# A change to a kernel

A Trainium2 kernel in raw Bass. Each change is traced through the code before it is run; then its result is given, and at the end why.

## The inputs

The reference program's inputs, by name, type and shape:

~~~text
x: float32 [6250, 512]
src: int32 [100000]
dst: int32 [100000]
L0_gnn_W1: float32 [512, 256]
L0_gnn_b1: float32 [256]
L0_gnn_W2: float32 [256, 512]
L0_gnn_b2: float32 [512]
L0_mix_kqv_w: float32 [512, 1536]
L0_mix_kqv_b: float32 [1536]
L0_mix_proj_w: float32 [512, 512]
L0_mix_proj_b: float32 [512]
L0_mix_n1_g: float32 [512]
L0_mix_n1_b: float32 [512]
L0_mix_n2_g: float32 [512]
L0_mix_n2_b: float32 [512]
L0_mix_mlp_w1: float32 [512, 512]
L0_mix_mlp_b1: float32 [512]
L0_mix_mlp_w2: float32 [512, 512]
L0_mix_mlp_b2: float32 [512]
L0_mix_w: float32 [256, 512]
L0_ffn_fc1_w: float32 [256, 512]
L0_ffn_fc1_b: float32 [256]
L0_ffn_fc2_w: float32 [256, 256]
L0_ffn_fc2_b: float32 [256]
~~~

## The kernel

This version passes the check below. Parts that the changes do not touch are left out, as marked.

~~~python
from contextlib import ExitStack
import numpy as np
import concourse.bass as bass
from concourse import mybir
F32, F32R, F16, BF16, I32 = (mybir.dt.float32, mybir.dt.float32r, mybir.dt.float16, mybir.dt.bfloat16,
                              mybir.dt.int32)
ALU, ACT = mybir.AluOpType, mybir.ActivationFunctionType
N, D, E = 6250, 512, 100000
P, NT = 125, 50
STEPS = NT // 2
HID, M, HL = 256, 256, 256
KC, KH = D // 128, HID // 128
# ... lines 13 to 19 stand in the diff
DST_BITS, SRC_BITS = 13, 13
KEY_BASE, BLANK_TILE = 1024, 60
# ... lines 22 to 27 left out
assert PAIRS % BP == 0 and EDGE_ROWS * EDGE_COLS == E
SORT = [(level, bit) for level in range(1, 18) for bit in reversed(range(level))]
# ... lines 30 to 35 left out
def sort_schedule(per_step):
    at, chunks = PRESORT, []
    while at < len(SORT):
        end = at + 1
        while end < len(SORT) and end - at < per_step and not turned(end):
            end += 1
        chunks.append((at, end))
        at = end
    return chunks
SORT_PARTS = sort_schedule(4)
SORTED = (len(SORT_PARTS) + 1) // 2
assert SORTED <= STEPS - 4
# ... lines 48 to 62 stand in the diff
TURN, SECOND, BETWEEN, THIRD, LAG = pair_counts()
LAST = STEPS + LAG
MORE_SLOTS = STEPS + 3 - LAG
SLOT = [u % 3 if u < MORE_SLOTS else (3 + u - MORE_SLOTS) % 7 for u in range(STEPS)]
USE = [SLOT[:u].count(SLOT[u]) for u in range(STEPS)]
IN_BANKS = STEPS - LAG + 1
EARLY = 2 * (STEPS - 2)
assert MORE_SLOTS >= 4 and IN_BANKS >= 1
# ... lines 71 to 79 left out
def build_program(nc, d):
    ctx = ExitStack()
    with ctx:
# ... lines 83 to 87 left out
        def sem(name):
            counters.append(new_sem(name))
            return counters[-1]
        def ev(name):
            if name not in events:
                events[name] = new_sem("ev_" + name)
            return events[name]
        ACC = sb("acc", NT * RW)
        STEP_WORDS, CONST_WORDS = 12736 + 2 * D, 6600
        EDGE_WORDS, LATE_WORDS, ATT_WORDS, RAW_AT = 2560, 7176, 10240, 10240 - RAW_WORDS
        with ExitStack() as shared:
            WEIGHTS, STEP, CONST = (shared.enter_context(nc.sbuf_tensor("sb_" + name, [128, words], F32)) for name, words in (
# ... lines 100 to 107 left out
        EDGE = WEIGHTS[:, LATE_WORDS:LATE_WORDS + EDGE_WORDS]
        ATT = WEIGHTS[:, LATE_WORDS + EDGE_WORDS:]
        def carver(region):
            at = [0]
            def take(*shape, dt=F32):
                n = int(np.prod(shape))
                words = n if dt in (F32, I32) else (n + 1) // 2
                v = region[:, at[0]:at[0] + words]
                at[0] += (words + 7) // 8 * 8
                assert at[0] <= region.shape[1] + 7, (at[0], region.shape)
                if dt is not F32:
                    v = v.bitcast(dt)
                    if dt is F16:
                        v = v[:, 0:n]
                if len(shape) == 2:
                    v = v.rearrange("p (a b) -> p a b", b=shape[1])
                elif len(shape) == 3:
                    v = v.rearrange("p (a b c) -> p a b c", b=shape[1], c=shape[2])
                return v
            return take
        words_of = lambda v: v.rearrange("p a b -> p (a b)")
        acc = ACC[:, :].rearrange("p (t f) -> p t f", f=RW)
        w1_grams = [W1_PARTS[:, h * UW:(h + 1) * UW] for h in (0, 1)]
        w1_rows = W1_PARTS[:, 2 * UW:2 * UW + 2 * KC * (HID + M)].rearrange("p (h c n) -> p h c n", h=2, c=KC)
# ... lines 132 to 135 left out
        raw_q = ATT[:, RAW_AT:]
        gram_q, fold_q, v_raw = raw_q[:, U_AT:F_AT], by_chunk(raw_q[:, F_AT:V_AT]), by_chunk(raw_q[:, V_AT:])
# ... lines 138 to 144 stand in the diff
        r_bits, up_bits, back_bits = (at_start(HID, dt=I32) for _ in range(3))
        at_start(3440)
        gnn1_raw = at_start(KC, HID)
# ... lines 148 to 156 stand in the diff
        slots = in_groups(2 * RING * RW)
        ring = slots.rearrange("p (s w) -> p s w", w=RW)
        ring_h = slots.bitcast(F16).rearrange("p (s w) -> p s w", w=2 * RW)
        HIGH, LOW_AND_ONE, ONE = slice(0, HID), slice(HID, 2 * HID + 1), slice(2 * HID, 2 * HID + 1)
        late = carver(ATT)
        mlp2_w, gnn2_w, fc1e, fc2_w = late(KC, D), late(KH, D), late(2, HL), late(2, HL)
# ... lines 163 to 175 stand in the diff
        b1_bc, bv_bc, bvp_bc, mb2_bc, b2_bc, fb2_bc = (
            const(HID), const(D), const(D), const(D), const(D), const(HL))
# ... lines 178 to 180 left out
        ones = const(128)
        neg_half, pos_half, neg_one, var4 = const(2), const(2), const(2), const(2, 2)
        eps_c = const(2)
# ... lines 184 to 196 stand in the diff
        s1_ = carver(STEP)
        s1_(2, KC, 2 * P)
# ... lines 199 to 205 left out
        rt, stat_junk, proj_w = s1_(2, HID), s1_(2, D), s1_(KC, D)
# ... lines 207 to 230 left out
        bank = [ctx.enter_context(nc.psum_tensor(f"bank{i}", [128, 512], F32)) for i in range(6)]
        BA, BB, BC, BD, BE, BF = bank
        turn_bank = ctx.enter_context(nc.psum_tensor("turn_bank", [128, COLS], F32))
        BG, BH = turn_bank[:, 0:512], turn_bank[:, 512:1024]
# ... lines 235 to 260 left out
        gathered = [new_sem(f"gathered{k}") for k in range(RING)]
# ... lines 262 to 266 left out
        (h_rows, tr, h_t, feat, feat_c, r_up, r_ok, kadd, hk_mm, qn, qt, qtc,
         y_mm, y_read, zadd, z_ok, m_mm, hits, g_mm, g_add, x_high) = (sem(n) for n in (
# ... lines 269 to 292 left out
        def _(sp):
# ... lines 294 to 302 left out
            sp.dma_start(dst_i[0:P], d["dst"].rearrange("(p j) -> p j", p=P)).then_inc(e_in, 16)
            for c in counters:
                sp.sem_inc(c, 1)
            sp.sem_inc(ev("counters_set"), 1)
            load_xt(passes[0])
# ... lines 308 to 314 stand in the diff
                sp.dma_start(t[:], s, allow_slow_non_contiguous=True).then_inc(rows_in, 16)
            table_v = rows(table)
# ... lines 317 to 329 left out
            def load_x2(t):
                sp.dma_start(x2[t.b][0:P], x_d[:, t.u * 2:t.u * 2 + 2, :]).then_inc(x2_ld[t.b], 16)
            sp.wait_ge(ev("rows_listed"), 1)
# ... lines 333 to 337 left out
            def load_yd(j, s):
                sp.wait_ge(y_st[s], 16 * (j + 1) + 1)
                sp.dma_start(y3[s][0:P], rows(y_d)[:, bass.ds(j * 4 + 2 * s, 2), :]).then_inc(y_ld[s], 16)
# ... lines 341 to 357 left out
            def load_xd(j, s):
                sp.dma_start(x3[0:P, s], x_d[:, bass.ds(j * 4 + 2 * s, 2), :]).then_inc(x3_ld[s], 16)
# ... lines 360 to 413 left out
            for k in range(7):
                sp.wait_ge(o_st[k], 16 * SLOT.count(k) + 1)
        @block.gpsimd
        def _(pool):
            blank = float(np.array((KEY_BASE + BLANK_TILE) << (SRC_BITS + 7) | 127 << DST_BITS, np.int32).view(np.float32))
            def loads(done, pairs):
                for t, s in pairs:
                    pool.dma_start(t, s, allow_slow_non_contiguous=True).then_inc(done, 16)
# ... lines 422 to 440 left out
            def row_scales(t):
                cols = slice(t.u * 2, t.u * 2 + 2)
# ... lines 443 to 448 left out
                pool.tensor_tensor(s12[0:P, cols], var4[0:P, 1], neg_half[0:P, :], ALU.pow).then_inc(scaled, 1)
                pool.wait_ge(scaled, t.u + 2)
            def low_halves(t):
                pool.wait_ge(r_high, t.u + 2)
                high, low = parted_h[t.b][0:P, :, 0:HID], parted_h[t.b][0:P, :, HID:2 * HID]
                pool.tensor_tensor(low, acc[0:P, t.u * 2:t.u * 2 + 2, 0:HID], high, ALU.subtract).then_inc(r_low, 1)
            for t in each_step(1):
# ... lines 456 to 458 left out
                if t.u == SORTED:
                    pool.wait_ge(ev("within"), 1)
                    pool.dma_start(iota_g, d["c_iota_g"]).then_inc(iota_in, 16)
# ... lines 462 to 464 left out
            pool.wait_ge(ev("rows_listed"), 1)
            issued = [0]
            def gathers(end):
                for n in range(issued[0], min(end, PAIRS)):
# ... lines 469 to 475 stand in the diff
                            in_offset=bass.IndirectOffsetOnAxis(ap=row_of[:, n, h:h + 1], axis=0)
                            ).then_inc(gathered[n % RING], 16)
                issued[0] = max(issued[0], min(end, PAIRS))
# ... lines 479 to 482 left out
            for v in range(LAST):
                gathers(TURN + sum(SECOND) + BETWEEN + sum(THIRD[:v]) + RING)
# ... lines 485 to 488 left out
        def _(pe):
# ... lines 490 to 527 left out
            bias_rows(BG, BH, vb_k, wt_k, kqb[:, 0:KC]).then_inc(made("k_grams")[0], 1)
# ... lines 529 to 534 left out
            fold(BE, qt_raw, wt, (0, 1)).then_inc(made("q_folds")[0], 1)
            def q_and_v(u):
                if u == 0:
                    first_grams((BG, BH), qt_raw).then_inc(made("q_grams")[0], 1)
                elif u == 1:
                    pe.wait_ge(*made("q_grams_kept"))
                    last_gram(BG, qt_raw)
                    bias_rows(BG, BH, vb_q, wt, kqb[:, KC:2 * KC]).then_inc(made("q_rest")[0], 1)
# ... lines 543 to 551 left out
            def product(bk, t, m, rhs):
                for c in range(KC):
                    high, low = (v[:, t.b, c, m * P:(m + 1) * P].bitcast(F32R) for v in (xh, xl))
# ... lines 555 to 558 left out
            def gram_product(bk, t, m, grams):
                odd = lambda v: v.rearrange("p (b i) -> p b i", i=128)
                outs = (bk[0:P, :], bk[0:P, 128:128 + M], bk[0:P, 256:256 + M], odd(bk[0:P, :])[:, 1::2, :])
                for c in range(KC):
                    at, n = (0, D) if c == 0 else (D + (c - 1) * M, M)
                    first, second = (v[:, at:at + n].bitcast(F32R) if c < 3 else odd(v[:, at:at + n].bitcast(F32R)) for v in grams)
                    high, low = (v[:, t.b, c, m * P:(m + 1) * P].bitcast(F32R) for v in (xh, xl))
# ... lines 566 to 574 left out
            def k_products(t, m):
# ... lines 576 to 578 left out
                gram_product((BA, BE)[m], t, m, w1_grams).then_inc(k_mm, 1)
# ... lines 580 to 582 left out
            def turn_keys(i):
                pe.wait_ge(sort_ok, sort_ops(i) + 1)
                for b in range(8):
                    mm = pe.transpose(turn_bank[:, b * 128:(b + 1) * 128], keys[i % 2][:, b * 128:(b + 1) * 128], ident[:, :])
                mm.then_inc(sort_tr, 1)
            def turn_for(part):
                if part < len(SORT_PARTS) and turned(SORT_PARTS[part][0]):
                    turn_keys(SORT_PARTS[part][0])
# ... lines 591 to 609 stand in the diff
                    pe.wait_ge(*made("q_folds_kept"))
                k_products(t, 1)
# ... lines 612 to 639 left out
            def q_product(t, m):
# ... lines 641 to 643 left out
                gram_product((BA, BG)[m], t, m, w2_grams).then_inc(k_mm, 1)
# ... lines 645 to 648 left out
            def groups(count):
                for n in range(group_at[0], group_at[0] + count):
# ... lines 651 to 666 stand in the diff
                pe.wait_ge(rows_in, 5 * 16 + 1)
                for c in range(KC):
# ... lines 669 to 672 left out
            def phase2(t, last):
                banks, counts = (BC, BD), spread(SECOND[t.u], 8)
                for m in (0, 1):
# ... lines 676 to 678 left out
                    for c in range(KC):
                        high, low = (v[:, t.b, c, m * P:(m + 1) * P].bitcast(F32R) for v in (xh, xl))
# ... lines 681 to 738 left out
            groups(TURN - TURN // 2)
# ... lines 740 to 742 left out
            def transposes(t):
                pe.wait_ge(h_rows, t.g + 2)
                pe.wait_ge(h_t, t.g * 2 + 1)
                for bk, cs in ((BF, (0, 1)), (BG, (2, 3))):
                    for i, c in enumerate(cs):
                        for m in (0, 1):
# ... lines 749 to 755 stand in the diff
                if i == 1:
                    pe.wait_ge(dl, max(1, t.u - LAG + 1))
                for c in (2 * i, 2 * i + 1):
                    for k in range(KC):
# ... lines 760 to 772 stand in the diff
                pe.wait_ge(ev_fc, 33)
                for i in range(2):
# ... lines 775 to 779 left out
            def acc_transposes(t):
                if t.u <= IN_BANKS:
                    pe.wait_ge(h_t, min(2 * STEPS, (t.u + LAG) * 2) + 1)
# ... lines 783 to 789 stand in the diff
                                          acc[0:P, t.u * 2 + m, c * 128:(c + 1) * 128], ident[0:P, 0:P])
                mm.then_inc(a_tr, 1)
            def w2_products(t):
                pe.wait_ge(a_t, t.u + 2)
                for m in (0, 1):
                    for c in range(KH):
                        mm = pe.matmul((BF, BG)[m][0:P, :], accT[:, c, m * P:(m + 1) * P], gnn2_w[:, c, :],
# ... lines 797 to 843 left out
            transposes(steps[0])
            groups(BETWEEN)
# ... lines 846 to 857 stand in the diff
                    if 0 <= b + 1:
# ... lines 859 to 868 stand in the diff
                    if a == 2:
# ... lines 870 to 884 stand in the diff
                    more = b + 2 < STEPS
                    if a == STEPS:
                        for m in (0, 1):
                            x1_opened(steps[b + 1], m)
                        x1_products(steps[b + 1])
                    ll_transposes(steps[b])
# ... lines 891 to 906 stand in the diff
            act.wait_ge(ev("consts"), 1)
            def stats(t):
                act.wait_ge(x_ld[t.b], t.loads * 16 + 17)
                act.wait_ge(st_sq, t.u + 1)
                for i in (0, 1):
                    act.activation(stat_junk[0:P, i], x_in[0:P, t.b, i], ACT.Copy,
                                   accum_out=sum_x[0:P, bass.ds(t.u * 2 + i, 1)]).then_inc(st_sum, 1)
                act.wait_ge(st_sum, t.u * 2 + 3)
                act.activation(nmean[0:P, bass.ds(t.u * 2, 2)], sum_x[0:P, bass.ds(t.u * 2, 2)], ACT.Copy,
# ... lines 916 to 921 left out
            def copy_hT(t, dst):
                for i, bk in ((0, BF), (1, BG)):
                    act.wait_ge(tr, t.g * 2 + i + 2)
                    act.copy(dst[:, t.s, 2 * i:2 * i + 2, :].rearrange("p a b -> p (a b)"), bk[:, 0:500]).then_inc(h_t, 1)
# ... lines 926 to 940 left out
            def kept(done, copies):
                for out, src, scale in copies:
                    mm = act.activation(out, src, ACT.Copy, scale=scale)
                mm.then_inc(made(done)[0], 1)
# ... lines 945 to 963 left out
            for t in each_step(1):
# ... lines 965 to 974 left out
                act.activation(acc[0:P, t.u * 2:t.u * 2 + 2, 0:HID], rt[0:P], ACT.Relu).then_inc(r_ok, 1)
                act.wait_ge(r_st[t.b], 16 * (t.u // 2) + 1)
                act.activation(parted_h[t.b][0:P, :, 0:HID], rt[0:P], ACT.Relu).then_inc(r_high, 1)
# ... lines 978 to 983 left out
            act.wait_ge(ev("rows_listed"), 1)
            act.copy(w2_halves[0][:, 0:V_AT].bitcast(F32R), raw_q[:, 0:V_AT]).then_inc(ev("q_high"), 1)
            def roots(first, end, even, odd, done):
                act.wait_ge(y_ok[0], even + 1)
                act.wait_ge(y_ok[1], odd + 1)
                act.activation(tmp_a[0:P, first:end], mv[0:P, first:end, 1], ACT.Sqrt, bias=eps_c[0:P, 1:2]).then_inc(ev(done), 1)
# ... lines 990 to 1077 left out
        def _(dve):
            dve.wait_ge(ev("counters_set"), 1)
            n_self = [0]
            def seq(inst):
                n_self[0] += 1
                inst.then_inc(dve_self, 1)
                dve.wait_ge(dve_self, n_self[0] + 1)
            def ts(out, in0, a, op0, b=None, op1=ALU.bypass):
                seq(dve.tensor_scalar(out, in0, a, b, op0, op1))
# ... lines 1087 to 1092 left out
            dve.drain().then_inc(ev("consts"), 1)
# ... lines 1094 to 1151 left out
            sorted_keys = keys[len(SORT) % 2]
# ... lines 1153 to 1156 left out
            def low_parts(t):
                dve.wait_ge(x_high, t.n + 2)
                dve.tensor_tensor(xl[:, t.b].bitcast(F32R), xt[:, t.b], xh[:, t.b], ALU.subtract).then_inc(split, 1)
            def gained(name, kt, weights, vb, b_cols, dots, sums):
# ... lines 1161 to 1176 left out
                dve.drain().then_inc(made(name)[0], 1)
# ... lines 1178 to 1183 left out
            dve.drain().then_inc(made("n1_columns")[0], 1)
# ... lines 1185 to 1187 left out
            dve.drain().then_inc(made("gnn1_squares")[0], 1)
# ... lines 1189 to 1199 left out
            dve.drain().then_inc(made("r_scales")[0], 1)
# ... lines 1201 to 1205 left out
            dve.drain().then_inc(made("r_down")[0], 1)
# ... lines 1207 to 1212 left out
            dve.drain().then_inc(made("gnn1_split")[0], 1)
# ... lines 1214 to 1228 left out
            dve.drain().then_inc(made("k_split")[0], 1)
            sort_stages(0, PRESORT)
            def q_and_v(u):
                if u == 1:
                    dve.wait_ge(*made("q_rest_kept"))
                    row_bias(bqw_bc, BG, BH, half_q)
                    dve.drain().then_inc(made("q_row")[0], 1)
                elif u == 2:
# ... lines 1237 to 1243 left out
                    dve.drain().then_inc(made("v_centred")[0], 1)
# ... lines 1245 to 1256 left out
            def kqw_rows(t, m, bk, row, ready):
                dve.wait_ge(w_mm, t.g * 2 + ready + 1)
                dve.wait_ge(ex, t.g * 2 + 1)
                dve.scalar_tensor_tensor(out=kw[0:P, m], in0=bk, scalar=s12[0:P, t.u * 2 + m:t.u * 2 + m + 1],
                                         in1=row[0:P, :], op0=ALU.mult, op1=ALU.add).then_inc(w_ok, 1)
            def square_sums(t, m, bk, x_rows):
                dve.wait_ge(k_mm, t.g * 2 + m + 2)
                dve.wait_ge(ex, t.g * 2 + 1)
                dve.scalar_tensor_tensor(out=kk[0:P, m], in0=bk[0:P, :], scalar=s12_sq[0:P, t.u * 2 + m:t.u * 2 + m + 1],
                                         in1=x_rows[0:P, m], op0=ALU.mult, op1=ALU.mult,
                                         accum_out=hsq[0:P, m:m + 1]).then_inc(sq, 1)
            own1 = Chain(dve_own[0], 1)
# ... lines 1269 to 1284 stand in the diff
                    seq(dve.tensor_tensor(end_g[0:NT, :], BG[0:NT, 0:1], after_tile[0:NT, :], ALU.add))
                    dve.wait_ge(iota_in, 16)
# ... lines 1287 to 1310 stand in the diff
            for t in each_step(1):
                own1.start(t)
                if t.u == 0:
                    seq(dve.memset(kps[0:P], 0.0))
# ... lines 1315 to 1317 left out
                for m in (0, 1):
                    square_sums(t, m, (BA, BE)[m], x_in[:, t.b])
                    kqw_rows(t, m, (BB, BF)[m][0:P, HID:HID + M], bkw_bc, m + 1)
                    dve.wait_ge(r_high, t.u + 1)
                    dve.scalar_tensor_tensor(out=rt[0:P, m], in0=(BB, BF)[m][0:P, 0:HID], scalar=s1[0:P, t.u * 2 + m:t.u * 2 + m + 1],
                                             in1=b1_bc[0:P, :], op0=ALU.mult, op1=ALU.add).then_inc(r_up, 1)
# ... lines 1324 to 1326 left out
                dve.tensor_tensor(kps[0:P], kps[0:P], kp[0:P], ALU.add).then_inc(kadd, 1)
# ... lines 1328 to 1330 left out
                if t.u == STEPS - 2:
                    dve.wait_ge(ev("v_high"), 1)
                    seq(dve.tensor_tensor(w2_values[1].bitcast(F32R), v_raw, w2_values[0], ALU.subtract))
# ... lines 1334 to 1358 stand in the diff
            one_hots(0)
            one_hots(1)
# ... lines 1361 to 1365 left out
            dve.drain().then_inc(ev("hk"), 1)
            add_groups(TURN // 2)
            dve.wait_ge(ev("q_high"), 1)
            seq(dve.tensor_tensor(w2_halves[1][:, 0:V_AT].bitcast(F32R), raw_q[:, 0:V_AT], w2_halves[0][:, 0:V_AT], ALU.subtract))
            dve.drain().then_inc(ev("q_split"), 1)
# ... lines 1371 to 1391 left out
            dve.drain().then_inc(ev("kptv"), 1)
# ... lines 1393 to 1396 left out
            dve.drain().then_inc(ev("pmat"), 1)
            add_groups(TURN - TURN // 2)
            def scales(first, end, needs, done):
                dve.wait_ge(ev(needs), 1)
                cols = slice(first, end)
                seq(dve.reciprocal(s1[0:P, cols], tmp_a[0:P, cols]))
                dve.scalar_tensor_tensor(out=nm12[0:P, cols], in0=mv[0:P, cols, 0], scalar=-1.0, in1=s1[0:P, cols],
                                         op0=ALU.mult, op1=ALU.mult).then_inc(ev(done), 1)
            def mlp_gains():
# ... lines 1406 to 1409 left out
                dve.drain().then_inc(ev("m1b_ok"), 1)
            def phase2(t, more, last):
                counts = spread(SECOND[t.u], 8)
# ... lines 1413 to 1438 left out
                for m, bk in enumerate((BC, BD)):
                    dve.wait_ge(y_mm, t.u * 2 + m + 2)
                    dve.scalar_tensor_tensor(out=y_out[0:P, t.s, m], in0=bk[0:P, :], scalar=s12[0:P, bass.ds(t.u * 2 + m, 1)],
                                             in1=bvp_bc[0:P, :], op0=ALU.mult, op1=ALU.add).then_inc(y_read, 1)
# ... lines 1443 to 1451 left out
            def late_weights():
# ... lines 1453 to 1457 left out
                dve.drain().then_inc(ev("w2_scaled"), 1)
            dve.wait_ge(rows_in, 6 * 16 + 1)
            def skip_rows(t):
# ... lines 1461 to 1463 left out
                dve.tensor_tensor(z3[0:P, t.s], x3[0:P, t.s], y3[t.s][0:P], ALU.add).then_inc(zadd, 1)
                dve.wait_ge(zadd, t.u + 2)
                own3(dve.tensor_tensor(z3[0:P, t.s], z3[0:P, t.s], mb2_bc[0:P, :].unsqueeze(1).to_broadcast([P, 2, D]),
                                       ALU.add))
            def z_rows(t):
                own3.wait()
                dve.wait_ge(m_mm, t.u + 2)
                for m, bk in ((0, BC), (1, BD)):
                    mm = dve.tensor_tensor(z3[0:P, t.s, m], z3[0:P, t.s, m], bk[0:P, :], ALU.add)
# ... lines 1473 to 1479 stand in the diff
                                                  in1=z[0:P, m], op0=ALU.mult, op1=ALU.add)
                mm.then_inc(with_b2, 1)
            def x1_rows(t):
# ... lines 1483 to 1499 left out
                dve.tensor_scalar(ve[0:P, t.s], mv4[0:P, t.s, :, 1], EPS1, None, ALU.add).then_inc(var_ok, 1)
            def ll_rows(t):
# ... lines 1502 to 1512 left out
                cols = t4[0:P].rearrange("p (c m) -> p c m", m=2)
                dve.wait_ge(ll_tr, t.u + 1)
                dve.scalar_tensor_tensor(out=ll[0:P], in0=cols[:, :, 0], scalar=nms[0:P, t.s:t.s + 1], in1=cols[:, :, 1],
                                         op0=ALU.add, op1=ALU.add).then_inc(llr, 1)
# ... lines 1517 to 1520 left out
            def out_rows(t):
                dve.wait_ge(f2, t.u + 2)
                dve.wait_ge(o_ok, t.u + 1)
                dve.scalar_tensor_tensor(out=dlt[0:P], in0=BB[0:P, 0:HL], scalar=0.5, in1=quarter[0:P, t.s],
                                         op0=ALU.mult, op1=ALU.add).then_inc(dl, 1)
                dve.wait_ge(dl, t.u + 2)
                dve.wait_ge(xu, t.u + 2)
                for m in (0, 1):
                    o = z_of(t)[0:P, m].rearrange("p (c m) -> p c m", m=2)
                    mm = dve.tensor_tensor(o, o, dlt[0:P].unsqueeze(2).to_broadcast([P, HL, 2]), ALU.add)
                mm.then_inc(o_ok, 1)
# ... lines 1532 to 1538 stand in the diff
                    late_weights()
                if a < STEPS:
# ... lines 1541 to 1556 stand in the diff
                        add_b2(steps[b + 2])
                    if b + 1 < STEPS:
# ... lines 1559 to 1571 stand in the diff
    "L0_mix_proj_b": (D,), "L0_mix_n1_g": (D,), "L0_mix_n1_b": (D,), "L0_mix_n2_g": (D,), "L0_mix_n2_b": (D,),
    "L0_mix_mlp_w1": (D, D), "L0_mix_mlp_b1": (D,), "L0_mix_mlp_w2": (D, D), "L0_mix_mlp_b2": (D,),
    "L0_ffn_fc1_b": (HL,), "L0_ffn_fc2_b": (HL,),
}
def shape_constants():
# ... lines 1577 to 1584 stand in the diff
    at = np.linspace(0.0, 1.0, D, dtype=np.float32) * np.float32(D // 2 - 1)
    low = np.clip(np.floor(at).astype(np.int32), 0, D // 2 - 2)
    w = at - low.astype(np.float32)
    interp = np.zeros((D, D // 2), np.float32)
    interp[np.arange(D), low] = np.float32(1) - w
    interp[np.arange(D), low + 1] += w
    c["interp"] = interp
    return {"c_" + name: np.ascontiguousarray(v) for name, v in c.items()}
# ... lines 1593 to 1610 left out
~~~

## The check

Each version is built for the chip and then run in the instruction-level simulator with its race detector on. The run must end, and the outputs must be finite and agree with the reference within bounds. A version can fail by a data race, a semaphore race, a deadlock, NaN or inf, wrong values, a read of memory that it has not written, or a refusal by the build. The simulator fills memory that was never written with NaN and refuses most reads of bytes that still belong to an earlier tile.

## Change 1, to the kernel above

~~~diff
--- before.py
+++ after.py
@@ -13,7 +13,9 @@
 RW = HID + 1
 EDGE_ROWS, EDGE_COLS = P, E // P
 COLS = 1024
-PAIRS = E // 256 + NT
+BLOCKS = E // 128
+GROUPS = BLOCKS + NT
+PAIRS = (GROUPS + 1) // 2
 BP = 4
 BATCHES = PAIRS // BP
 RING = 3 * BP
@@ -48,15 +50,16 @@
 def pair_counts():
     turn, second, between = 8, [8] * STEPS, 8
     start, third, lag = turn + sum(second) + between, [], 1
-    while start + sum(third) < PAIRS - NT + 2:
-        third.append(min(8, PAIRS - NT + 2 - start - sum(third)))
+    needed = lambda u: (BLOCKS + 2 * u + 3) // 2
+    while start + sum(third) < needed(0):
+        third.append(min(8, needed(0) - start - sum(third)))
     lag = len(third) + 1
     while start + sum(third) < PAIRS:
-        third.append(min(8 if len(third) < STEPS else 4, PAIRS - start - sum(third)))
+        third.append(min(8, PAIRS - start - sum(third)))
     third += [0] * (STEPS + lag - len(third))
     done = lambda v: start + sum(third[:v])
     assert done(len(third)) == PAIRS
-    assert all(done(lag + u - 1) >= PAIRS - NT + 2 * u + 2 for u in range(STEPS))
+    assert all(done(lag + u - 1) >= min(PAIRS, needed(u)) for u in range(STEPS))
     return turn, second, between, third, lag
 def spread(count, parts):
     return [count * (i + 1) // parts - count * i // parts for i in range(parts)]
@@ -138,7 +141,7 @@
         raw_a = carver(ATT[:, 0:RAW_AT])
         kt_raw, wt, wt_k, vb_q, vb4 = raw_a(KC, D), raw_a(KC, M), raw_a(KC, M), raw_a(KC, 128), raw_a(KC, 128)
         raw_a(D)
-        s12_sq = raw_a(NT)
+        s12_sq, iota_p = raw_a(NT), raw_a(P)
         vg4 = words_of(wt_k)[:, 0:D].rearrange("p (c n) -> p c n", c=KC)
         at_start = carver(ACC)
         w1_sq, r_norm, r_scale, r_back = at_start(KC, HID), at_start(HID), at_start(HID), at_start(HID)
@@ -148,9 +151,9 @@
         src_i, dst_i, src_row = at_start(EDGE_COLS, dt=I32), at_start(EDGE_COLS, dt=I32), at_start(EDGE_COLS)
         lane_row, src_key = at_start(EDGE_COLS), at_start(EDGE_COLS, dt=I32)
         at_turn = carver(ATT[:, 0:V_AT])
-        pick, tile_at = at_turn(4, PAIRS), at_turn(PAIRS)
+        pick, tile_at = at_turn(8, PAIRS, dt=F16), at_turn(2 * PAIRS, dt=F16)
         x2 = [ATT[:, RAW_WORDS:RAW_WORDS + 2 * D], STEP[:, STEP_WORDS - 2 * D:]]
-        src_f, dst_f = x2
+        src_parts, dst_parts = ([v[:, i * D:(i + 1) * D].bitcast(F16) for i in (0, 1)] for v in x2)
         x2 = [v.rearrange("p (a b) -> p a b", b=D) for v in x2]
         in_groups = carver(LATE)
         hit = [in_groups(2 * BP, P, dt=F16), in_groups(2 * BP, P, dt=F16)]
@@ -163,13 +166,12 @@
         hT3, z_first, accT, t4 = late(2, KC, 2 * P), [late(2, D) for _ in range(3)], late(KH, 2 * P), late(D)
         edge = carver(EDGE)
         keys = [edge(COLS), edge(COLS)]
-        last_bits, last_tile, within, iota_p = edge(4, dt=I32), edge(4), edge(4, NT), edge(P)
+        last_bits, last_tile, within = edge(8, dt=I32), edge(8), edge(8, NT)
         in_edge = carver(EDGE)
-        iota_g, past = in_edge(PAIRS), in_edge(PAIRS, dt=F16)
+        iota_g, past, pair_off = in_edge(2 * PAIRS), in_edge(2 * PAIRS, dt=F16), in_edge(2 * PAIRS, dt=I32)
+        row_of, pair_at, lanes_at = iota_g.bitcast(I32).rearrange("p (n h) -> p n h", h=2), past, in_edge(PAIRS)
         key_bits = carver(EDGE)(COLS, dt=I32)
         pair_at = iota_g
-        in_edge = carver(EDGE)
-        row_of, lane_of = in_edge(PAIRS, 2, dt=I32), in_edge(PAIRS, 2, dt=F16)
         const = carver(CONST)
         ident = const(128)
         pmat = const(KH, D)
@@ -184,13 +186,13 @@
         n1g, n1b, n2g, n2b = const(KC), const(KC), const(KC), const(KC)
         kqb, m1b, f1b, mean_w = const(2 * KC), const(KC), const(2), const(128)
         iota_h, r_down = const(P, dt=F16), const(2)
-        pair_off = const(PAIRS, dt=I32)
+        lane_of = [lanes_at, const(PAIRS)]
         sum_x, nmean, ssq = const(NT), const(NT), const(NT)
         s1, s12, sinv12, nm12, tmp_a, tmp_b = (const(NT) for _ in range(6))
         mv = const(NT, 2)
         stat6 = const(2, 6)
         ones_h = const(128, dt=F16)
-        after_tile, end_g, part4 = const(1), const(1), const(4)
+        after_tile, end_g, part8 = const(1), const(1), const(8)
         ks_bc = const(M)
         zero_row = const(M)
         mvs, tiny, quiet, pool_tiny = const(2, 2), const(1), const(2), const(2)
@@ -308,7 +310,7 @@
             load_rows(passes[0])
             load_xt(passes[1])
             load_rows(passes[1])
-            for t, s in ((ident, "ident"), (iota_p, "iota_p"), (after_tile, "after_tile"), (part4, "part4")):
+            for t, s in ((ident, "ident"), (iota_p, "iota_p"), (after_tile, "after_tile"), (part8, "part8")):
                 sp.dma_start(t[:, :], d["c_" + s]).then_inc(c_in, 16)
             for t, s in ((fb2_bc, d["L0_ffn_fc2_b"].partition_broadcast(128)), (n2g, col(d["L0_mix_n2_g"])),
                          (n2b, col(d["L0_mix_n2_b"])), (m1b, col(d["L0_mix_mlp_b1"])), (f1b, col(d["L0_ffn_fc1_b"]))):
@@ -469,7 +471,7 @@
                     if n == 0:
                         pool.wait_ge(w_mm, STEPS * 2 + 1)
                     if n >= RING:
-                        pool.wait_ge(g_mm, n - RING + 2)
+                        pool.wait_ge(g_mm, 2 * (n - RING) + 3)
                     for h in (0, 1):
                         pool.indirect_dma_start(
                             out=ring[:, n % RING * 2 + h, 0:HID], out_offset=None, in_=table,
@@ -591,19 +593,22 @@
             def sort_part(u):
                 if u == SORTED + 1:
                     pe.wait_ge(ev("within"), 1)
-                    for q in range(4):
-                        mm = pe.matmul(BG[0:NT, 0:1], within[:, q, :], ones[:, 0:1], start=q == 0, stop=q == 3)
+                    for q in range(8):
+                        mm = pe.matmul(BG[0:NT, 0:1], within[:, q, :], ones[:, 0:1], start=q == 0, stop=q == 7)
                     mm.then_inc(ev("pe_ends"), 1)
                 elif u == SORTED + 2:
                     pe.wait_ge(ev("past"), 1)
-                    pe.matmul(BH[:, 0:PAIRS], ones_h[0:NT, :], past[0:NT, :], start=True, stop=True).then_inc(ev("pe_tiles"), 1)
+                    for i, bk in ((0, BG), (1, BH)):
+                        mm = pe.matmul(bk[:, 0:PAIRS], ones_h[0:NT, :], past[0:NT, i * PAIRS:(i + 1) * PAIRS], start=True, stop=True)
+                    mm.then_inc(ev("pe_tiles"), 1)
                 elif u in (SORTED + 3, SORTED + 4):
-                    values, needs, done = ((dst_f, "picks", "pe_rows"), (src_f, "rows_read", "pe_lanes"))[u - SORTED - 3]
+                    needs, done = (("picks", "pe_rows"), ("rows_read", "pe_lanes"))[u - SORTED - 3]
                     pe.wait_ge(ev(needs), 1)
-                    for h, bk in enumerate((BG, BH)):
-                        for q in range(4):
-                            mm = pe.matmul(bk[:, 0:PAIRS], values[:, q * 256 + h * 128:q * 256 + (h + 1) * 128], pick[:, q, :],
-                                           start=q == 0, stop=q == 3)
+                    for bk, parts in ((BG, dst_parts), (BH, src_parts)):
+                        for q in range(8):
+                            for i, part in enumerate(parts):
+                                mm = pe.matmul(bk[:, 0:PAIRS], part[:, q * 128:(q + 1) * 128], pick[:, q, :],
+                                               start=q + i == 0, stop=q + i == 8)
                     mm.then_inc(ev(done), 1)
             def phase1(t, last):
                 if t.u == 0:
@@ -651,16 +656,12 @@
                     if n % BP == 0:
                         pe.wait_ge(hits, n // BP + 2)
                     pe.wait_ge(gathered[n % RING], 32 * (n // RING + 1))
-                    if n >= 2:
-                        pe.wait_ge(g_add, n)
                     for h in (0, 1):
-                        bk, one_hot, row = (BE, BH)[n % 2], hit[n // BP % 2][:, n % BP * 2 + h, :], ring_h[:, n % RING * 2 + h]
-                        if h == 0:
-                            pe.matmul(bk[0:P, 0:RW], one_hot, row[:, LOW_AND_ONE], start=True, stop=False)
-                        mm = pe.matmul(bk[0:P, 0:HID], one_hot, row[:, HIGH], start=False, stop=False)
-                        if h == 1:
-                            mm = pe.matmul(bk[0:P, 0:RW], one_hot, row[:, LOW_AND_ONE], start=False, stop=True)
-                    mm.then_inc(g_mm, 1)
+                        if n > 0:
+                            pe.wait_ge(g_add, 2 * n + h)
+                        bk, one_hot, row = (BE, BH)[h], hit[n // BP % 2][:, n % BP * 2 + h, :], ring_h[:, n % RING * 2 + h]
+                        pe.matmul(bk[0:P, 0:RW], one_hot, row[:, LOW_AND_ONE], start=True, stop=False)
+                        pe.matmul(bk[0:P, 0:HID], one_hot, row[:, HIGH], start=False, stop=True).then_inc(g_mm, 1)
                 group_at[0] += count
             def mlp_bias():
                 pe.wait_ge(w1_in, 16)
@@ -749,7 +750,7 @@
                             last = pe.transpose(bk[:, i * 250 + m * P:i * 250 + m * P + P],
                                                 h3[0:P, m, c * 128:(c + 1) * 128], ident[0:P, 0:P])
                     last.then_inc(tr, 1)
-            def features(t, i):
+            def features(t, i, between):
                 bk = (BA, BB)[i]
                 pe.wait_ge(h_t, t.g * 2 + 3)
                 pe.wait_ge(feat_c, t.g * 2 + i + 1)
@@ -760,13 +761,17 @@
                         last = pe.matmul(bk[:, (c % 2) * 250:(c % 2) * 250 + 2 * P],
                                          mlp1_w[:, k, c * 128:(c + 1) * 128], hT3[:, t.s, k, :],
                                          start=k == 0, stop=k == KC - 1)
+                    if c == 2 * i:
+                        groups(between)
                 last.then_inc(feat, 1)
-            def mlp2(t, i):
+            def mlp2(t, i, between):
                 pe.wait_ge(feat_c, t.u * 2 + i + 2)
                 for m in (0, 1):
                     for k in (2 * i, 2 * i + 1):
                         mm = pe.matmul((BC, BD)[m][0:P, :], gT3[:, k, m * P:(m + 1) * P], mlp2_w[:, k, :],
                                        start=k == 0, stop=k == KC - 1)
+                    if m == 0:
+                        groups(between)
                 if i == 1:
                     mm.then_inc(m_mm, 1)
             def tail_weights():
@@ -783,7 +788,7 @@
                     pe.wait_ge(x1_ok, t.u + 1)
                 else:
                     pe.wait_ge(dl, t.u - 1)
-                pe.wait_ge(g_add, PAIRS - NT + 2 * t.u + 2 + 1)
+                pe.wait_ge(g_add, BLOCKS + 2 * t.u + 2 + 1)
                 for c in range(KH):
                     for m in (0, 1):
                         mm = pe.transpose(sums_bank(t)[:, c * 250 + m * P:c * 250 + (m + 1) * P],
@@ -846,12 +851,12 @@
             pe.wait_ge(y_read, 2 * STEPS + 1)
             for v in range(LAST):
                 a, b = v, v - LAG
-                counts = spread(THIRD[v], 4)
+                counts = spread(THIRD[v], 8)
                 if a < STEPS:
                     if 0 <= b + 1:
                         acc_transposes(steps[b + 1])
-                    features(steps[a], 0)
-                    groups(counts[0])
+                    features(steps[a], 0, counts[0])
+                    groups(counts[1])
                     if b + 1 == 0:
                         pe.wait_ge(late_in, 2 * 16 + 1)
                         pe.wait_ge(ev("w2_scaled"), 1)
@@ -859,10 +864,10 @@
                         w2_products(steps[b + 1])
                     if 0 <= b:
                         ll_transposes(steps[b])
-                    features(steps[a], 1)
+                    features(steps[a], 1, counts[2])
                     if 0 <= b:
                         fc1(steps[b])
-                    groups(counts[1])
+                    groups(counts[3])
                     pe.wait_ge(z_ok, a + 1)
                     if a == 0:
                         pe.wait_ge(w2m_in, 16)
@@ -870,15 +875,15 @@
                         tail_weights()
                     if 0 <= b:
                         pe.wait_ge(gl, b + 2)
-                    mlp2(steps[a], 0)
-                    groups(counts[2])
+                    mlp2(steps[a], 0, counts[4])
+                    groups(counts[5])
                     if 0 <= b:
                         fc2(steps[b])
-                    mlp2(steps[a], 1)
+                    mlp2(steps[a], 1, counts[6])
                     if a + 1 < STEPS:
                         pe.wait_ge(x1_ok, max(0, b + 2) + 1)
                         transposes(steps[a + 1])
-                    groups(counts[3])
+                    groups(counts[7])
                     if a + 1 == STEPS:
                         acc_transposes(steps[b + 2])
                 else:
@@ -891,16 +896,12 @@
                     if more:
                         acc_transposes(steps[b + 2])
                         x1_opened(steps[b + 2], 0)
-                    groups(counts[0])
                     fc1(steps[b])
                     if more:
                         x1_opened(steps[b + 2], 1)
-                    groups(counts[1])
                     fc2(steps[b])
-                    groups(counts[2])
                     if more:
                         x1_products(steps[b + 2])
-                    groups(counts[3])
         @block.scalar
         def _(act):
             act.wait_ge(ev("counters_set"), 1)
@@ -1269,16 +1270,20 @@
             def rank_part(u):
                 if u == SORTED:
                     dve.wait_ge(sort_ok, sort_n[0] + 1)
-                    ts(key_bits, sorted_keys.bitcast(I32), 2 ** DST_BITS - 1, ALU.bitwise_and)
-                    seq(dve.tensor_copy(dst_f, key_bits))
-                    ts(key_bits, sorted_keys.bitcast(I32), DST_BITS, ALU.logical_shift_right, 2 ** SRC_BITS - 1, ALU.bitwise_and)
-                    seq(dve.tensor_copy(src_f, key_bits))
-                    last_keys = sorted_keys.bitcast(I32).rearrange("p (q c) -> p q c", c=256)[:, :, 255]
+                    in_word = 2 ** DST_BITS - 1
+                    for parts, shift, low in ((dst_parts, 0, 63), (src_parts, DST_BITS, 127)):
+                        for part, bits in zip(parts, (in_word - low, low)):
+                            if shift:
+                                ts(key_bits, sorted_keys.bitcast(I32), shift, ALU.logical_shift_right, bits, ALU.bitwise_and)
+                            else:
+                                ts(key_bits, sorted_keys.bitcast(I32), bits, ALU.bitwise_and)
+                            seq(dve.tensor_copy(part, key_bits))
+                    last_keys = sorted_keys.bitcast(I32).rearrange("p (q c) -> p q c", c=128)[:, :, 127]
                     ts(last_bits, last_keys, SRC_BITS + 7, ALU.logical_shift_right)
                     ts(last_tile, last_bits, float(KEY_BASE), ALU.subtract)
                     seq(dve.tensor_copy(iota_h[:, :], iota_p[:, :]))
-                    dve.tensor_tensor(within, last_tile.unsqueeze(2).to_broadcast([128, 4, NT]),
-                                      iota_p[:, 0:NT].unsqueeze(1).to_broadcast([128, 4, NT]), ALU.is_le
+                    dve.tensor_tensor(within, last_tile.unsqueeze(2).to_broadcast([128, 8, NT]),
+                                      iota_p[:, 0:NT].unsqueeze(1).to_broadcast([128, 8, NT]), ALU.is_le
                                       ).then_inc(ev("within"), 1)
                 elif u == SORTED + 1:
                     dve.wait_ge(ev("pe_ends"), 1)
@@ -1287,24 +1292,27 @@
                     dve.tensor_scalar(past[0:NT, :], iota_g[0:NT, :], end_g[0:NT, 0:1], None, ALU.is_ge).then_inc(ev("past"), 1)
                 elif u == SORTED + 2:
                     dve.wait_ge(ev("pe_tiles"), 1)
-                    seq(dve.tensor_scalar(pair_off[0:1, :], BH[0:1, 0:PAIRS], float(NT - 1), float(RW), ALU.min, ALU.mult))
-                    seq(dve.tensor_tensor(pair_at, iota_g, BH[:, 0:PAIRS], ALU.subtract))
-                    seq(dve.tensor_scalar(tile_at, BH[:, 0:PAIRS], -128.0, None, ALU.mult))
-                    for q in range(4):
-                        mm = dve.tensor_scalar(pick[:, q, :], pair_at, part4[:, q:q + 1], None, ALU.is_equal)
+                    for i, bk in ((0, BG), (1, BH)):
+                        cols = slice(i * PAIRS, (i + 1) * PAIRS)
+                        dve.tensor_scalar(pair_off[0:1, cols], bk[0:1, 0:PAIRS], float(NT - 1), float(RW), ALU.min, ALU.mult)
+                        dve.tensor_tensor(pair_at[:, cols], iota_g[:, cols], bk[:, 0:PAIRS], ALU.subtract)
+                        mm = dve.tensor_scalar(tile_at[:, cols], bk[:, 0:PAIRS], -128.0, None, ALU.mult)
                     seq(mm)
-                    dve.drain().then_inc(ev("picks"), 1)
-                elif u == SORTED + 3:
-                    dve.wait_ge(ev("pe_rows"), 1)
-                    for h, bk in ((0, BG), (1, BH)):
-                        mm = dve.tensor_copy(row_of[:, :, h], bk[:, 0:PAIRS])
-                    mm.then_inc(ev("rows_read"), 1)
-                elif u == SORTED + 4:
-                    dve.wait_ge(ev("pe_lanes"), 1)
-                    for h, bk in ((0, BG), (1, BH)):
-                        mm = dve.tensor_tensor(lane_of[:, :, h], bk[:, 0:PAIRS], tile_at, ALU.add)
-                    seq(mm)
-                    dve.drain().then_inc(ev("rows_listed"), 1)
+                    blocks_picked(0, "picks")
+                elif u in (SORTED + 3, SORTED + 4):
+                    i = u - SORTED - 3
+                    dve.wait_ge(ev(("pe_rows", "pe_lanes")[i]), 1)
+                    dve.tensor_copy(row_of.rearrange("p n h -> p (n h)")[:, i * PAIRS:(i + 1) * PAIRS], BG[:, 0:PAIRS])
+                    seq(dve.tensor_tensor(lane_of[i], BH[:, 0:PAIRS], tile_at[:, i * PAIRS:(i + 1) * PAIRS], ALU.add))
+                    if i == 0:
+                        blocks_picked(1, "rows_read")
+                    else:
+                        dve.drain().then_inc(ev("rows_listed"), 1)
+            def blocks_picked(i, done):
+                for q in range(8):
+                    mm = dve.tensor_scalar(pick[:, q, :], pair_at[:, i * PAIRS:(i + 1) * PAIRS], part8[:, q:q + 1], None, ALU.is_equal)
+                seq(mm)
+                dve.drain().then_inc(ev(done), 1)
             def sort_part(part):
                 if part < len(SORT_PARTS):
                     sort_stages(*SORT_PARTS[part])
@@ -1334,25 +1342,27 @@
                     dve.drain().then_inc(ev("v_split"), 1)
             def one_hots(q):
                 if q > 1:
-                    dve.wait_ge(g_mm, BP * (q - 1) + 1)
-                dve.tensor_tensor(hit[q % 2], iota_h.unsqueeze(1).to_broadcast([128, 2 * BP, P]),
-                                  lane_of.rearrange("p n h -> p (n h)")[:, q * 2 * BP:(q + 1) * 2 * BP].unsqueeze(2).to_broadcast(
-                                      [128, 2 * BP, P]), ALU.is_equal).then_inc(hits, 1)
+                    dve.wait_ge(g_mm, 2 * BP * (q - 1) + 1)
+                for k in range(2 * BP):
+                    g = 2 * BP * q + k
+                    mm = dve.tensor_scalar(hit[q % 2][:, k, :], iota_h[:, :], lane_of[g // PAIRS][:, g % PAIRS:g % PAIRS + 1], None,
+                                           ALU.is_equal)
+                mm.then_inc(hits, 1)
             added, offs = [0], {}
             def add_groups(count):
-                for n in range(added[0], added[0] + count):
-                    if n % BP == 0:
+                for i in range(2 * added[0], 2 * (added[0] + count)):
+                    if i % BP == 0:
                         _, here = nc.values_load_multi_w_load_instructions(
-                            pair_off[0:1, n:n + BP], engines=[mybir.EngineType.DVE], min_val=0, max_val=(NT - 1) * RW,
+                            pair_off[0:1, i:i + BP], engines=[mybir.EngineType.DVE], min_val=0, max_val=(NT - 1) * RW,
                             skip_runtime_bounds_check_because="the offsets are clamped where they are written")
-                        offs.update(zip(range(n, n + BP), here))
-                    dve.wait_ge(g_mm, n + 2)
-                    if n > 0:
-                        dve.wait_ge(g_add, n + 1)
-                    dst = ACC[0:P, bass.ds(offs[n], RW)]
-                    dve.tensor_tensor(dst, dst, (BE, BH)[n % 2][0:P, 0:RW], ALU.add).then_inc(g_add, 1)
-                    if n % BP == BP - 1 and n // BP + 2 < BATCHES:
-                        one_hots(n // BP + 2)
+                        offs.update(zip(range(i, i + BP), here))
+                    dve.wait_ge(g_mm, i + 2)
+                    if i > 0:
+                        dve.wait_ge(g_add, i + 1)
+                    dst = ACC[0:P, bass.ds(offs[i], RW)]
+                    dve.tensor_tensor(dst, dst, (BE, BH)[i % 2][0:P, 0:RW], ALU.add).then_inc(g_add, 1)
+                    if i % (2 * BP) == 2 * BP - 1 and i // (2 * BP) + 2 < BATCHES:
+                        one_hots(i // (2 * BP) + 2)
                 added[0] += count
             dve.wait_ge(w_mm, STEPS * 2 + 1)
             seq(dve.memset(ring_h[:, :, ONE], 1.0))
@@ -1473,7 +1483,7 @@
                 mm.then_inc(z_ok, 1)
             def add_b2(t):
                 dve.wait_ge(z_ld[SLOT[t.u]], 16 * USE[t.u] + 17)
-                dve.wait_ge(g_add, PAIRS - NT + 2 * t.u + 2 + 1)
+                dve.wait_ge(g_add, BLOCKS + 2 * t.u + 2 + 1)
                 z = z_of(t)
                 for m in (0, 1):
                     mm = dve.scalar_tensor_tensor(out=z[0:P, m], in0=b2_bc[0:P, :], scalar=acc[0:P, t.u * 2 + m, HID:RW],
@@ -1532,7 +1542,7 @@
             steps = each_step(0)
             for v in range(LAST):
                 a, b = v, v - LAG
-                counts = spread(THIRD[v], 4)
+                counts = spread(THIRD[v], 8)
                 if a == 2:
                     scales(EARLY, NT, "other_roots", "other_scales")
                 elif a == 3:
@@ -1541,16 +1551,17 @@
                     if 0 <= b + 1:
                         add_b2(steps[b + 1])
                     skip_rows(steps[a])
+                    add_groups(counts[0])
                     if 0 <= b + 1:
                         x1_rows(steps[b + 1])
-                    add_groups(counts[0] + counts[1])
+                    add_groups(sum(counts[1:5]))
                     if 0 <= b:
                         out_rows(steps[b])
                     if 0 <= b + 1:
                         ll_rows(steps[b + 1])
-                    add_groups(counts[2])
+                    add_groups(sum(counts[5:7]))
                     z_rows(steps[a])
-                    add_groups(counts[3])
+                    add_groups(counts[7])
                 else:
                     if a == STEPS:
                         add_b2(steps[b + 1])
@@ -1559,13 +1570,11 @@
                         x1_rows(steps[b + 1])
                     if a > STEPS and b + 3 < STEPS:
                         add_b2(steps[b + 3])
-                    add_groups(counts[0] + counts[1])
                     if b + 1 < STEPS:
                         ll_rows(steps[b + 1])
                     out_rows(steps[b])
                     if a == STEPS:
                         add_b2(steps[b + 3])
-                    add_groups(counts[2] + counts[3])
 IN_SHAPES = {
     "x": (N, D), "src": (E,), "dst": (E,), "L0_gnn_W1": (D, HID), "L0_gnn_b1": (HID,), "L0_gnn_W2": (HID, D),
     "L0_gnn_b2": (D,), "L0_mix_kqv_w": (D, 3 * D), "L0_mix_kqv_b": (3 * D,), "L0_mix_proj_w": (D, D),
@@ -1577,8 +1586,8 @@
     k = np.arange(128)
     c = {
         "after_tile": (k + 1).astype(np.float32)[:, None],
-        "part4": (4 * k[:, None] + np.arange(4)).astype(np.float32),
-        "iota_g": np.tile(np.arange(PAIRS, dtype=np.float32), (128, 1)),
+        "part8": (8 * k[:, None] + np.arange(8)).astype(np.float32),
+        "iota_g": np.tile(np.arange(2 * PAIRS, dtype=np.float32), (128, 1)),
         "iota_p": np.tile(np.arange(P, dtype=np.float32), (128, 1)),
         "ident": np.eye(128, dtype=np.float32),
     }
~~~

### Trace

1. Hunks in order.
 - Constants: BLOCKS = 781, GROUPS = 831, PAIRS = 416 (was 440), BATCHES = 104.
 - pair_counts: new `needed` and a new assert.
 - raw_a gains iota_p. at_turn: pick (8, PAIRS) and tile_at in F16. src_parts and dst_parts replace src_f and dst_f.
 - EDGE carvings: 8-wide last_bits, last_tile and within; iota_g, past, pair_off, row_of, lanes_at.
 - CONST: lane_of's second half, part8.
 - SP loads part8. Pool's ring wait counts groups.
 - PE: sort_part uses BG and BH; groups gives each group its own bank; features and mlp2 take groups inside; g_add thresholds; third-phase order; no groups in the tail.
 - DVE: rank_part, blocks_picked, one_hots, add_groups, thresholds, third-phase order.
 - Host constants part8 and iota_g.

2. Counts. 100000 edges fill 781.25 blocks of 128, so 782 blocks contain edges. With 49 tile borders there are at most 831 (tile, block) groups, which is GROUPS. 416 % 4 = 0. start = 8 + 200 + 8 = 216 and needed(0) = 784 // 2 = 392, so third gets 22 eights and lag = 23, as the old formula gave. Then 24 pairs remain: three more eights, 25 entries, and 23 zeros follow. done(22) = 392 >= 392; done(23) = 400 >= 393; done(24) = 408 >= 394; done(25) = 416. The asserts hold. All groups now run at v < 25 = STEPS, so the calls removed from the else branches would have counts of zero.

3. Space. edge: 2048 + 8 + 8 + 400 = 2464 words of 2560. in_edge: 832 + 416 + 832 + 416 = 2496. at_turn: 1664 + 416 = 2080, against 2200 before. CONST loses 440 and gains 416; part4 was already rounded to 8. raw_a ends at 5632 + 56 + 128 = 5816 of RAW_AT. RAW_WORDS is defined in a left-out line, so this bound cannot be closed here.

4. Does `pair_at = iota_g`, which survives as a context line, break the new `pair_at` = past? The later assignment wins, so pair_at is fp32 and shares bytes with row_of. At SORTED+2 each half is updated in place. blocks_picked(0) reads columns 0:416 and finishes before "picks". At SORTED+3 row_of writes flat columns 0:416, whose picks are finished. blocks_picked(1) then reads 416:832, still intact. SORTED+4 overwrites 416:832 only after `pe_lanes`. The alias is harmless.

5. EDGE overlaps. past covers words 832:1248, over keys[0] and keys[1]. It is written after "pe_ends", when the key reads are complete. len(SORT) = 153, so sorted_keys is keys[1] and key_bits on keys[0] does not destroy it. pair_off covers 1248:2080, reaching 16 words into within (2064:2464). It is written after "pe_tiles", while within was consumed by "pe_ends". lanes_at follows later. The iota_g DMA (0:832) waits for "within", behind every key_bits read. No printed line reuses EDGE afterwards.

6. Ranking. Row p, block q is block 8p+q, matching part8 and `c=128` with column 127. For tile 49, end = 781 + 50 = 831, because block 781 ends in a blank. Group 831 sees tile 50 and block 781: the real edges there have fields below 6400 and give negative lanes, while blanks give 7807 - 6400 = 1407. No lane matches, and the offset is clamped to 49 * 257.

7. Is F16 exact? dst splits into masks 8128 and 63, src into 8064 and 127. Each part has at most 7 significant bits. tile_at reaches -6400 = -50 * 128, also exact. PSUM sums are fp32. `start=q + i == 0` is true only at (0, 0) and `stop=q + i == 8` only at (7, 1), so both parts accumulate into one group of 416 columns. The operands are F16 on both sides, and each part view is 512 words = 1024 halves.

8. Bank handover in ranking. BG is read into end_g before "past", then PE writes BG and BH. DVE reads both and drains into "picks" before PE rewrites them. At SORTED+3 the BG copy precedes `seq(...)` of lane_of and the drain into "rows_read". pick is rewritten only after "pe_rows". Vector is a strict FIFO, and a semaphore wait precedes each consumer. The three unsequenced instructions per half touch disjoint outputs and do not read one another. Each has one PSUM tensor input.

9. Group semaphores, each starting at 1. Group i = 2n+h waits for `g_add >= i` when n > 0, so i-1 adds, the last being group i-2 in the same bank. For i = 2 that is one add, group 0. For i = 831 it is 830 adds, through group 829. DVE waits for `g_mm >= i + 2`, so group i is finished. Pool's 2(n-12)+3 means both halves of pair n-12; n = 12 gives 3. one_hots(2) waits for 9, the eight groups of batch 0. The final batch is 103, made at i = 815. lane_of[g // 416] matches the two lane halves.

10. Accumulation: LOW_AND_ONE covers columns 0:257 with start=True, and HIGH adds on 0:256. Column 256 gets its single value from the first matmul. No matmul with `stop=True` writes that column. The Trainium skill's page on PSUM says last_mm has no observable effect on hardware, so the value is right.

11. Does the new order deadlock? PE's lead shrinks from two pairs to one, since group i needs group i-2 added. In the third phase each part is one pair, G0 to G7.
 - PE: feature c0, G0, c1, G1, w2_products, G2 inside features 1, fc1, G3, G4 inside mlp2 0, G5, fc2, G6 inside mlp2 1, G7.
 - DVE: G0, x1_rows, G1 to G4, out_rows, ll_rows, G5 and G6, z_rows, G7.
 PE reaches w2_products needing only G0's adds, which DVE makes before x1_rows. PE reaches fc2 needing only G4's adds, made before out_rows. ll_tr for step b comes before G2. m_mm needs G5's adds, made before z_rows, whose own m_mm wait follows. G7 needs G6's. Each wait has its producer ahead of it.

12. First accumulated read: v = 22, u = 0 waits for g_add >= 784, or 783 adds; 784 were made by the end of v = 21. v = 23 needs 785 adds of 800. At u = 24 the need is 831 of 832. Groups inside features fall between completed c chains, and inside mlp2 between BC and BD; they write BE and BH, so open BC/BD sums keep their written-bits.

13. Does the reduced lead hurt phase2? Its `spread(SECOND[t.u], 8)` also gives one pair per part, but the relative places of groups and add_groups are in left-out lines. TURN and BETWEEN blocks hold four or eight pairs, above even the old lead, so PE already needed DVE to reach those adds before going on. Only phase2 stays unclosed.

14. Weighing: no printed line leads to a fault. The riskiest new access is pair_at sharing bytes with row_of, closed by the half-by-half `i * PAIRS:(i + 1) * PAIRS` writes and the drains. The remaining risks are the shorter lead in phase2 and the unprinted RAW_AT bound. The forecast is a pass.

Verdict before the run: it passes the check (chance of passing: 79 in 100).

### Result

The version passed the check. It also gave the right result on a Trainium2 chip.

## Why change 1 passed

A near version deadlocked:

~~~text
DeadlockException: Deadlock detected!
simulate(): machine quiescent with 18 timeline(s) still parked — deadlock:
  Core 0: DVE waits for PE, PE waits for DVE.
  Core 0: DVE is stuck at I-25866 (EventSemaphore, just before kernel.py:1499): s_w2_products (Sem195) is 1 and must be >= 2. PE I-12195 (Matmult, kernel.py:801) would add 1, but comes 8 instructions after I-12
~~~

From that version to this one:

~~~diff
--- before.py
+++ after.py
@@ -1552,12 +1552,13 @@
                         add_b2(steps[b + 1])
                     skip_rows(steps[a])
+                    add_groups(counts[0])
                     if 0 <= b + 1:
                         x1_rows(steps[b + 1])
-                    add_groups(sum(counts[0:4]))
+                    add_groups(sum(counts[1:5]))
                     if 0 <= b:
                         out_rows(steps[b])
                     if 0 <= b + 1:
                         ll_rows(steps[b + 1])
-                    add_groups(sum(counts[4:7]))
+                    add_groups(sum(counts[5:7]))
                     z_rows(steps[a])
                     add_groups(counts[7])
~~~

The tightest place is the third phase. `pe.wait_ge(g_add, 2 * n + h)` lets PE run only one pair ahead of the adds, while a DVE helper may wait for a PE result that comes after several pairs. Here `features(steps[a], 0, counts[0])` and `groups(counts[1])` precede `w2_products`. At v = 22 each of the eight parts is one pair, so the `counts[1]` pair needs both adds of the `counts[0]` pair. DVE makes them in `add_groups(counts[0])`, placed before `x1_rows`.

The near version put all of `sum(counts[0:4])` after `x1_rows`. Its message shows DVE stuck with s_w2_products at 1 where 2 is required, the matmul that would raise it not reached, and each engine waiting for the other. PE's own blocking wait is cut off in the message; by the code it is likely a g_add wait of the `counts[1]` pair.

The same differing lines close a second cycle, not run separately. `groups(counts[5])` precedes `fc2` and needs the `counts[4]` adds, and `out_rows` waits for f2. The old slice stopped before part 4; `sum(counts[1:5])` includes it.

The rule comes from the code: before DVE waits for a PE result, it must have made every add that PE needs to reach that result. The message confirms it for `x1_rows`.

The trace in hindsight. The forecast was right. Step 11 decided it: it derives that w2_products needs "only G0's adds" and fc2 needs "only G4's adds", which are the two placements in the corrected lines. The recounts hold: 416 pairs, lag 23, 783 adds at u = 0, 831 at u = 24, final batch made at i = 815. Step 3 left the RAW_AT bound open and step 13 left phase2's order open, both on left-out lines; the pass settles them. The trace did not test the moved iota_p (words 5688 to 5813) against src_parts in ATT. If the carver's assert holds, RAW_WORDS is at most 4431, so src_parts ends by 5455 and does not reach it.

To carry over. When a change shortens the lead of a matmul producer over its adder or moves its groups among other work, list for each DVE wait on a PE result the groups PE must issue first, and check that DVE has already made the adds those groups wait for.
